# A change to a kernel

A Trainium2 kernel in raw Bass. Each change is traced through the code before it is run; then its result is given, and at the end why.

## The inputs

From the reference program:

~~~python
kernel_name = 'mk_gnn_ffn_d2_gnn_r32_990f7c'
~~~

The reference program's inputs, by name, type and shape:

~~~text
x: float32 [3125, 256]
src: int32 [53125]
dst: int32 [53125]
edge_weight: float32 [53125]
L0_gnn_W1: float32 [256, 1024]
L0_gnn_b1: float32 [1024]
L0_gnn_gamma: float32 [1024]
L0_gnn_beta: float32 [1024]
L0_gnn_W2: float32 [1024, 256]
L0_gnn_b2: float32 [256]
L0_ffn_router_w: float32 [8, 256]
L0_ffn_w1: float32 [8, 256, 256]
L0_ffn_b1: float32 [8, 256]
L0_ffn_w2: float32 [8, 256, 256]
L0_ffn_b2: float32 [8, 256]
L1_gnn_W: float32 [256, 512]
L1_gnn_b: float32 [256]
L1_ffn_gate_w: float32 [256, 16]
L1_ffn_gate_b: float32 [16]
L1_ffn_w1: float32 [16, 256, 512]
L1_ffn_b1: float32 [16, 512]
L1_ffn_w2: float32 [16, 512, 256]
L1_ffn_b2: float32 [16, 256]
L1_ffn_gamma: float32 [256]
L1_ffn_beta: float32 [256]
~~~

## The kernel

This version passes the check below. Parts that the changes do not touch are left out, as marked.

~~~python
import concourse.bass as bass
from concourse import mybir
from contextlib import ExitStack
fp32 = mybir.dt.float32
i32 = mybir.dt.int32
u32 = mybir.dt.uint32
ALU = mybir.AluOpType
ACT = mybir.ActivationFunctionType
AX = mybir.AxisListType
ds = bass.ds
N = 3125
D = 256
NE = 53125
P = 125
T = N // P
DC = D // 128
# ... lines 17 to 19 left out
WIN = KS * 128
GROUP = 6
GROUPS = KS // GROUP
ROUNDS = -(-NE // WIN)
NE_PAD = 25 * WIN
NE_LEN = NE_PAD + ROUNDS * WIN
NO_NODE = 1 << 20
REGION = -(-N // 128) * 128 + 128
U = 5
# ... lines 29 to 31 left out
def gnn_moe(nc, x, src, dst, edge_weight, L0_gnn_W1, L0_gnn_b1, L0_gnn_gamma, L0_gnn_beta, L0_gnn_W2,
            L0_gnn_b2, L0_ffn_router_w, L0_ffn_w1, L0_ffn_b1, L0_ffn_w2, L0_ffn_b2, L1_gnn_W, L1_gnn_b,
# ... lines 34 to 39 left out
    with ctx:
# ... lines 41 to 44 left out
        def sem(name):
            s = nc.alloc_semaphore(f"{name}_{stage[0]}")
            stage_sems.append(s)
            return s
        def end_stage():
            nc.clear_and_free_semaphores(list(stage_sems))
            stage_sems.clear()
            stage[0] += 1
            nc.all_engine_barrier()
# ... lines 54 to 56 left out
        dst_pad = dram("dst_pad", [NE_LEN], i32)
        ew_pad = dram("ew_pad", [NE_LEN])
        xn_dram = dram("xn_dram", [N, D])
        slots_in = dram("slots_in", [max(E0, E1) * REGION, D])
        slots_out = dram("slots_out", [SLOTS, D])
        xres = sb("xres", [P, T, D])
        tok = sb("tok", [P, T, D])
        arena = sb("arena", [128, 32768])
        work = sb("work", [128, 4096])
        def view(t, at, dims, parts=128):
            size = 1
            for d in dims:
                size *= d
            flat = t[0:parts, at:at + size]
            names = "abcd"[:len(dims)]
            if len(dims) == 1:
                return flat
            return flat.rearrange(f"p ({' '.join(names)}) -> p {' '.join(names)}",
                                  **{n: d for n, d in zip(names, dims)})
        h1T = view(arena, 0, [HC, N])
        ROWS = HC * N
        rows = view(arena, ROWS, [KS, D + 1])
        masks = view(arena, ROWS + KS * (D + 1), [KS, P])
        x3 = view(arena, 16384, [T, D], P)
        w1g = view(work, 0, [DC, HID])
        bn6 = view(work, 2048, [HC, T, 6])
        hT = view(work, 3248, [2 * DC, P])
        w2g = view(arena, ROWS, [HC, D])
        b2g_bc = view(arena, ROWS + HC * D, [D])
        gb_bc = view(work, 2304, [D])
        wT = view(arena, 16384 + T * D, [2 * DC, D])
        wraw = view(arena, ROWS, [DC, 2 * D])
        ident = sb("ident", [128, 128])
        ones = sb("ones", [128, 128])
        before = sb("before", [P, P])
# ... lines 92 to 98 left out
        eps = sb("eps", [128, 1])
        pad_i = view(arena, 5120, [179], 25).bitcast(i32)
        pad_z = view(arena, 5376, [179], 25)
# ... lines 102 to 114 left out
        degree = sb("degree", [P, T])
        rdegree = sb("rdegree", [P, T])
        mean_v = sb("mean_v", [P, T])
        mv = sb("mv", [P, T, 2])
        st6 = sb("st6", [P, T, 6])
        rstd = sb("rstd", [P, T])
# ... lines 121 to 124 left out
        vec_rows = view(arena, 4352, [128], VROWS)
        vecs = sb("vecs", [128, VROWS])
        b1g, gam, bet = (vecs[:, i * HC:(i + 1) * HC] for i in range(3))
        EB0, EB1 = 3 * HC, 3 * HC + E0 * F0 // 128
        gateb_bc = sb("gateb_bc", [128, E1])
        router = view(arena, 4608, [D], E0)
        gateT = [sb("gateT0", [128, DC, E0]), sb("gateT1", [128, DC, E1])]
        g_col = sb("g_col", [128, DC])
        i_first = sb("i_first", [1, 1], i32)
# ... lines 134 to 140 stand in the diff
                n[0] += 1
                ins.then_inc(s, 1)
                eng.wait_ge(s, n[0])
            link.count = n
            return link
# ... lines 146 to 170 stand in the diff
                act.dma_start(vec_rows[HC:2 * HC, :], L0_gnn_gamma.rearrange("(m p) -> m p", p=128)).then_inc(s_w, 16)
                act.dma_start(vec_rows[2 * HC:3 * HC, :], L0_gnn_beta.rearrange("(m p) -> m p", p=128)).then_inc(s_w, 16)
                act.dma_start(vec_rows[EB0:EB1, :], L0_ffn_b1.rearrange("e (c p) -> (e c) p", p=128)).then_inc(s_w, 16)
                act.dma_start(vec_rows[EB1:VROWS, :], L1_ffn_b1.rearrange("e (c p) -> (e c) p", p=128)).then_inc(s_w, 16)
                act.dma_start(router[:, :], L0_ffn_router_w).then_inc(s_w, 16)
                act.dma_start(w1g, L0_gnn_W1.rearrange("(c p) h -> p c h", p=128)).then_inc(s_wg, 16)
# ... lines 177 to 185 stand in the diff
                pool.memset(ident[:, :], 0.0).then_inc(s_const, 1)
                pool.memset(ones[:, :], 1.0).then_inc(s_const, 1)
                pool.memset(before[:, :], 1.0).then_inc(s_const, 1)
                pool.memset(eps[:, :], LN_EPS).then_inc(s_const, 1)
                pool.iota(node_row[:, :], [[1, P]], base=0, channel_multiplier=0,
                          allow_small_or_imprecise_dtypes=True).then_inc(s_const, 1)
# ... lines 192 to 199 left out
                pool.memset(degree[:, :], 0.0).then_inc(s_const, 1)
                pool.wait_ge(s_const, 13)
                pool.affine_select(out=ident[:, :], in_=ident[:, :], compare_op=ALU.not_equal, fill=1.0,
# ... lines 203 to 205 left out
            @block.tensor
            def _(pe):
                pe.wait_ge(s_const, 15)
                pe.wait_ge(s_w, 16 * 6)
                nc.tensor.transpose(psum[0][:, 0:VROWS], vec_rows[:, :], ident[0:VROWS, 0:VROWS])
                for c in range(DC):
                    last = nc.tensor.transpose(psum[1][:, c * E0:(c + 1) * E0], router[:, c * 128:(c + 1) * 128], ident[0:E0, 0:E0])
                last.then_inc(s_tr, 1)
                pe.wait_ge(s_cnt, 1)
                nc.tensor.matmul(psum[4][0:1, 0:T + 2], ones[0:P, 0:1], cols, start=True, stop=True).then_inc(s_tr, 1)
            @block.vector
            def _(dve):
# ... lines 218 to 231 stand in the diff
                link(nc.vector.tensor_copy(table[:, :], psum[4][0:1, 0:T + 2]))
                link(nc.vector.memset(table[:, T:T + 1], float(NE)))
                link(nc.vector.tensor_tensor(gaps[:, :], table[:, 1:T + 1], table[:, 0:T], ALU.subtract))
                link(nc.vector.tensor_reduce(scal[:, 0:1], gaps[:, :], AX.X, ALU.max))
                link(nc.vector.tensor_scalar(scal[:, 0:1], scal[:, 0:1], float(WIN), None, ALU.is_gt))
                link(nc.vector.tensor_scalar(scal[:, 1:2], table[:, T + 1:T + 2], 0.0, None, ALU.is_gt))
                link(nc.vector.tensor_tensor(scal[:, 2:3], scal[:, 0:1], scal[:, 1:2], ALU.max))
# ... lines 239 to 274 stand in the diff
            s_row = [sem(f"s_row{layer}_{j}") for j in range(KS)]
            s_local = sem(f"s_local{layer}"); s_mask = sem(f"s_mask{layer}"); s_used = sem(f"s_used{layer}")
            s_sum = sem(f"s_sum{layer}"); s_kept = sem(f"s_kept{layer}"); s_t = sem(f"s_t{layer}")
            s_ht = sem(f"s_ht{layer}"); s_proj = sem(f"s_proj{layer}"); s_post = sem(f"s_post{layer}")
            s_f = sem(f"s_f{layer}"); s_one = sem(f"s_one{layer}")
            s_nop = sem(f"s_nop{layer}"); s_nop2 = sem(f"s_nop2{layer}"); s_tmp = sem(f"s_tmp{layer}")
# ... lines 281 to 288 left out
            with nc.Block() as block:
# ... lines 290 to 295 left out
                @block.sync
                def _(sp):
                    def body(r, g, t, w, rb):
                        sp.wait_ge(s_used, CREDIT + (g - U + 1) * GROUPS)
                        if weighted:
                            sp.sem_inc(s_nop2, 1)
                            sp.wait_ge(s_t, U + g - U + 1)
                        sp.sem_inc(s_nop2, 1)
                        at = sp.value_load(starts[0:1, ds(t, 1)], min_val=0, max_val=NE)
                        at = sp.snap(at + r * WIN)
                        for to, frm in ((meta_src, src_pad), (meta_dst, dst_pad), (meta_ew, ew_pad)):
                            sp.dma_start(to[:, w, :], frm[ds(at, WIN)].rearrange("(p j) -> p j", j=KS)).then_inc(s_meta[w], 16)
                        if weighted:
                            sp.dma_start(fbuf[:, w, :], xn_dram[ds(t * P, P), :]).then_inc(s_meta[w], 16)
                    windows(sp, body)
                @block.gpsimd
                def _(pool):
                    nc.gpsimd.memset(rows[:, :, D:D + 1], 1.0).then_inc(s_one, 1)
                    nc.gpsimd.memset(tok[:, :, :], 0.0).then_inc(s_one, 1) if weighted else None
                    def body(r, g, t, w, rb):
                        pool.wait_ge(s_meta[w], (rb + 1) * META)
                        pool.sem_inc(s_nop, 1)
                        for j in range(KS):
                            if j % GROUP == 0:
                                pool.wait_ge(s_used, CREDIT + (g - 1) * GROUPS + j // GROUP + 1)
                                pool.sem_inc(s_nop, 1)
                            nc.gpsimd.indirect_dma_start(
                                out=rows[:, j, 0:D], out_offset=None, in_=xn_dram[:, :],
                                in_offset=bass.IndirectOffsetOnAxis(ap=meta_src[:, w, j:j + 1], axis=0)).then_inc(s_row[j], 16)
                    windows(pool, body)
                @block.vector
                def _(dve):
# ... lines 328 to 331 left out
                    def body(r, g, t, w, rb):
                        dve.wait_ge(s_meta[w], (rb + 1) * META)
                        nc.vector.tensor_scalar(dst_local[:, w, :], meta_dst[:, w, :], node_base[:, ds(t, 1)], None,
                                                ALU.subtract).then_inc(s_local, 1)
                        dve.wait_ge(s_local, g + 1)
                        for j in range(KS):
                            if j % GROUP == 0:
                                dve.wait_ge(s_used, CREDIT + (g - 1) * GROUPS + j // GROUP + 1)
                            if weighted:
                                m = nc.vector.tensor_scalar(masks[:, j, :], node_row[:, :], dst_local[:, w, j:j + 1],
                                                            meta_ew[:, w, j:j + 1], ALU.is_equal, ALU.mult)
# ... lines 343 to 352 left out
                        nc.vector.tensor_tensor(summed[:, w % 2, 0:D], acc[0:P, 0:D], tok[:, ds(t, 1), :],
                                                ALU.add).then_inc(s_sum, 1)
                        if not weighted:
                            nc.vector.tensor_tensor(degree[:, ds(t, 1)], acc[0:P, D:D + 1], degree[:, ds(t, 1)],
                                                    ALU.add).then_inc(s_sum, 1)
                            for q in range(2):
                                dve.wait_ge(s_proj, 2 * g + q + 1)
                                nc.vector.tensor_tensor(
                                    h1T[:, 4 * q:4 * q + 4, ds(t * P, P)],
                                    psum[4 + q][:, 0:4 * P].rearrange("p (m n) -> p m n", m=4),
                                    b1g[:, 4 * q:4 * q + 4].unsqueeze(2).broadcast_to([128, 4, P]), ALU.add).then_inc(s_post, 1)
                            for m in range(HC):
                                if m % 4 == 0:
                                    dve.wait_ge(s_post, ONE + 2 * g + m // 4 + 1)
                                last = nc.vector.bn_stats(bn6[:, m, ds(t, 1), :], h1T[:, m, ds(t * P, P)])
                        else:
                            dve.wait_ge(s_sum, ONE + g + 1)
                            nc.vector.tensor_scalar(hm[:, w % 2, :], summed[:, w % 2, 0:D], rdegree[:, ds(t, 1)], None,
                                                    ALU.mult).then_inc(s_post, 1)
                            dve.wait_ge(s_proj, g + 1)
                            nc.vector.tensor_tensor(relu_in[:, w % 2, :], psum[4 + w % 2][0:P, 0:D], gb_bc[0:P, :],
                                                    ALU.add).then_inc(s_tmp, 1)
                            dve.wait_ge(s_tmp, ONE + g + 1)
                            nc.vector.scalar_tensor_tensor(x3[:, ds(t, 1), :], relu_in[:, w % 2:w % 2 + 1, :], 0.0,
                                                           xres[:, ds(t, 1), :], ALU.max, ALU.add)
                    windows(dve, body)
                @block.tensor
                def _(pe):
# ... lines 381 to 384 left out
                    def body(r, g, t, w, rb):
# ... lines 386 to 398 left out
                        if not weighted:
                            for c in range(DC):
                                last = nc.tensor.transpose(psum[2][:, c * P:(c + 1) * P], summed[:, w % 2, c * 128:(c + 1) * 128],
                                                           ident[0:P, 0:P])
                            last.then_inc(s_t, 1)
                            pe.wait_ge(s_ht, g + 1)
                            pe.wait_ge(s_post, ONE + 2 * g)
                            for q in range(2):
                                for m in range(4):
                                    for c in range(DC):
                                        last = nc.tensor.matmul(psum[4 + q][:, m * P:(m + 1) * P],
                                                                w1g[:, c, (4 * q + m) * 128:(4 * q + m + 1) * 128],
                                                                hT[:, c, :], start=(c == 0), stop=(c == DC - 1))
                                last.then_inc(s_proj, 1)
                        else:
                            pe.wait_ge(s_post, ONE + g + 1)
                            pe.wait_ge(s_meta[w], (rb + 1) * META)
                            for c in range(2 * DC):
                                frm = fbuf[:, w, c * 128:(c + 1) * 128] if c < DC else hm[:, w % 2, (c - DC) * 128:(c - DC + 1) * 128]
                                last = nc.tensor.transpose(psum[2][:, c * P:(c + 1) * P], frm, ident[0:P, 0:P])
                            last.then_inc(s_t, 1)
                            pe.wait_ge(s_ht, g + 1)
                            pe.wait_ge(s_tmp, ONE + (g - 1 if w >= 1 else g))
                            for c in range(2 * DC):
                                last = nc.tensor.matmul(psum[4 + w % 2][0:P, 0:D], hT[:, c, :], wT[:, c, :],
                                                        start=(c == 0), stop=(c == 2 * DC - 1))
                            last.then_inc(s_proj, 1)
                    windows(pe, body)
                @block.scalar
                def _(act):
                    if weighted:
                        first = act.value_load(i_first[0:1, 0:1], min_val=0, max_val=N - 1)
                        act.dma_start(g_col[:, :], xn_dram[ds(first, 1), :].rearrange("a (c p) -> p (a c)", p=128),
                                      allow_slow_non_contiguous=True).then_inc(s_f, 16)
                        act.wait_ge(s_f, 16)
                    act.sem_inc(s_kept, ONE)
                    def body(r, g, t, w, rb):
                        act.wait_ge(s_sum, ONE + (g + 1) * (1 if weighted else 2))
                        nc.scalar.copy(tok[:, ds(t, 1), :], summed[:, w % 2:w % 2 + 1, 0:D]).then_inc(s_kept, 1)
                        if not weighted:
                            act.wait_ge(s_t, g + 1 + TC)
                            nc.scalar.copy(hT[:, 0:DC, :], psum[2][:, 0:DC * P].rearrange("p (c n) -> p c n", c=DC)).then_inc(s_ht, 1)
                        else:
                            act.wait_ge(s_t, g + 1 + TC)
                            nc.scalar.copy(hT[:, 0:DC, :], psum[2][:, 0:DC * P].rearrange("p (c n) -> p c n", c=DC))
                            for c in range(DC):
                                a = nc.scalar.activation(hT[:, DC + c, :], psum[2][:, (DC + c) * P:(DC + c + 1) * P], ACT.Copy,
                                                         scale=g_col[:, c:c + 1])
                            a.then_inc(s_ht, 1)
                    windows(act, body)
        def dispatch(layer, E, F, w1, w2, softmax_first):
            NT = moe_tiles(E)
            FC = F // 128
            B = T // U
            first = layer == 0
# ... lines 454 to 475 left out
            s_w2 = sem("s_w2"); s_wl = sem("s_wl"); s_bn = sem("s_bn"); s_bns = sem("s_bns"); s_norm = sem("s_norm")
            s_y = sem("s_y"); s_ycopy = sem("s_ycopy"); s_x = sem("s_x"); s_st = sem("s_st"); s_var = sem("s_var")
            s_sq = sem("s_sq"); s_rs = sem("s_rs"); s_tok = sem("s_tok"); s_lt = sem("s_lt"); s_lc = sem("s_lc")
            s_lg = sem("s_lg"); s_lgr = sem("s_lgr"); s_both = sem("s_both"); s_rank = sem("s_rank"); s_rkr = sem("s_rkr")
            s_pos = sem("s_pos"); s_total = sem("s_total"); s_own = sem("s_own"); s_top = sem("s_top"); s_shift = sem("s_shift")
            s_ex = sem("s_ex"); s_sc = sem("s_sc"); s_pad = sem("s_pad"); s_padrow = sem("s_padrow"); s_cum = sem("s_cum")
            with nc.Block() as block:
                @block.sync
                def _(sp):
                    if first:
                        sp.dma_start(w2g, L0_gnn_W2.rearrange("(m p) d -> p m d", p=128)).then_inc(s_w2, 16)
                        sp.dma_start(b2g_bc, L0_gnn_b2.partition_broadcast(128)).then_inc(s_w2, 16)
                        sp.wait_ge(s_w2, 32)
                    for e in range(E):
                        sp.dma_start(w1s[:, e * DC * F:(e + 1) * DC * F].rearrange("p (c f) -> p c f", c=DC),
                                     w1[e].rearrange("(c p) f -> p c f", p=128)).then_inc(s_wl, 16)
                    if not first:
                        sp.wait_ge(s_x, T)
                    for e in range(early):
                        sp.dma_start(w2s[:, e * FC * D:(e + 1) * FC * D].rearrange("p (c d) -> p c d", c=FC),
                                     w2[e].rearrange("(c p) d -> p c d", p=128)).then_inc(s_wl, 16)
                    sp.wait_ge(s_wl, 16 * (E + early))
                    sp.wait_ge(s_padrow, 1)
                    for e in range(E):
                        row = sp.value_load(pad_row[0:1, e:e + 1], min_val=e * REGION, max_val=e * REGION + N)
                        sp.dma_start(slots_in[ds(row, 128), :], zero_rows[:, :]).then_inc(s_pad, 16)
                    sp.wait_ge(s_pad, 16 * E)
                @block.scalar
                def _(act):
# ... lines 505 to 518 left out
                    def roots(b):
                        act.wait_ge(s_var, (b + 1) * U)
                        nc.scalar.activation(mean_v[:, b * U:(b + 1) * U], mv[:, b * U:(b + 1) * U, 1], ACT.Sqrt,
                                             bias=eps[0:P, :]).then_inc(s_sq, 1)
# ... lines 523 to 545 left out
                def _(pool):
                    for t in range(T):
                        if t % U == 0:
                            pool.wait_ge(s_pos, t // U + 1)
                        for k in range(2):
                            nc.gpsimd.indirect_dma_start(
                                out=slots_in[:, :], out_offset=bass.IndirectOffsetOnAxis(ap=pos_in[:, t, k:k + 1], axis=0),
                                in_=tok[:, t, :], in_offset=None).then_inc(s_sc, 16)
                    pool.wait_ge(s_sc, 16 * 2 * T)
                @block.tensor
                def _(pe):
                    def product(t):
                        if t >= 2:
                            pe.wait_ge(s_ycopy, t - 1)
                        for m in range(HC):
                            if t % U == 0:
                                pe.wait_ge(s_norm, t // U * HC + m + 1)
                            last = nc.tensor.matmul(psum[t % 2][0:P, 0:D], h1T[:, m, t * P:(t + 1) * P], w2g[:, m, :],
                                                    start=(m == 0), stop=(m == HC - 1))
                        last.then_inc(s_y, 1)
                    def logits(t):
# ... lines 567 to 570 left out
                        for c in range(DC):
                            last = nc.tensor.matmul(psum[4 + b % 2][0:P, (t % U) * E:(t % U + 1) * E], tT[:, t % 4, c, :],
                                                    gateT[layer][:, c, :], start=(c == 0), stop=(c == DC - 1))
                        last.then_inc(s_lg, 1)
                    def transposes_and_logits(b):
                        for t in range(b * U, (b + 1) * U):
# ... lines 577 to 579 left out
                            for c in range(DC):
                                last = nc.tensor.transpose(psum[2 + t % 2][:, c * P:(c + 1) * P], tok[:, t, c * 128:(c + 1) * 128],
# ... lines 582 to 586 left out
                    def ranks(b):
# ... lines 588 to 592 left out
                        last = nc.tensor.matmul(to, ones[0:P, 0:P], cum[:, b * U:(b + 1) * U, :].rearrange("p t e -> p (t e)"), start=False, stop=True)
# ... lines 594 to 618 left out
                def _(dve):
# ... lines 620 to 764 left out
        def experts_stage(layer, E, F, w1, w2, act_fn):
            NT = moe_tiles(E)
            FC = F // 128
            eb = EB0 if layer == 0 else EB1
            w1s, w2s, early = expert_weights(layer, E, F)
            _, _, _, _, tile_expert, tile_row, _ = routing(E)
            G = 8
            S = 4
            assert NT % G == 0 and G % S == 0
            xin = view(work, 0, [S, D])
# ... lines 775 to 777 left out
            s_xi = [sem(f"s_xi{layer}_{w}") for w in range(S)]
            s_yo = [sem(f"s_yo{layer}_{q}") for q in range(2)]
            s_xt = sem(f"s_xt{layer}"); s_xc = sem(f"s_xc{layer}"); s_h = sem(f"s_h{layer}"); s_hc = sem(f"s_hc{layer}")
            s_g = sem(f"s_g{layer}"); s_gc = sem(f"s_gc{layer}"); s_o2 = sem(f"s_o2{layer}"); s_oc = sem(f"s_oc{layer}")
            s_gb = sem("s_gb"); s_w2l = sem(f"s_w2l{layer}"); s_went = sem(f"s_went{layer}"); s_stored = sem(f"s_stored{layer}")
            with nc.Block() as block:
                def groups(eng, body, engine=None):
                    def step(i, more):
                        experts = []
                        if engine is not None:
                            _, experts = nc.values_load_multi_w_load_instructions(
# ... lines 789 to 794 left out
                def _(sp):
                    def load(n, slot):
                        row = sp.value_load(tile_row[0:1, ds(n, 1)], min_val=0, max_val=E * REGION - 128)
                        sp.dma_start(xin[:, slot, :], slots_in[ds(row, 128), :]).then_inc(s_xi[slot], 16)
                    for w in range(S):
                        load(w, w)
                    if layer == 1:
                        sp.dma_start(fbet_bc, L1_ffn_beta.partition_broadcast(128)).then_inc(s_gb, 16)
                        sp.dma_start(fgam_bc[:, :], L1_ffn_gamma.partition_broadcast(128)).then_inc(s_gb, 16)
# ... lines 804 to 816 left out
                @block.tensor
                def _(pe):
                    def x_transposes(i, w):
                        pe.wait_ge(s_xi[w % S], (i * (G // S) + w // S + 1) * 16)
                        for c in range(DC):
                            at = (w % 2) * D + c * 128
                            last = nc.tensor.transpose(psum[4 + w % S // 2][:, at:at + 128], xin[:, w % S, c * 128:(c + 1) * 128], ident[:, :])
                        last.then_inc(s_xt, 1)
# ... lines 825 to 829 left out
                    def body(i, experts, more):
                        def first_product(w):
                            pe.wait_ge(s_xc, i * (G // 2) + w // 2 + 1)
                            pe.wait_ge(s_gc, i * G + w + 1)
                            for c in range(DC):
                                last = nc.tensor.matmul(psum[w % S][:, 0:F], xT[:, w % S, c * 128:(c + 1) * 128],
                                                        w1s[:, ds(experts[w] * (DC * F) + c * F, F)], start=(c == 0), stop=(c == DC - 1))
                            last.then_inc(s_h, 1)
                        def hidden_transposes(w):
                            pe.wait_ge(s_hc, i * G + w + 1)
                            for c in range(FC):
                                last = nc.tensor.transpose(psum[w % S][:, c * 128:(c + 1) * 128], hN[:, w % 2, c * 128:(c + 1) * 128], ident[:, :])
                            last.then_inc(s_g, 1)
                        def second_product(w):
                            pe.wait_ge(s_gc, S + i * G + w + 1)
                            pe.wait_ge(s_oc, i * (G // 2) + w // 2 + 1)
                            for c in range(FC):
                                last = nc.tensor.matmul(psum[6 + w % S // 2][:, (w % 2) * D:(w % 2) * D + D],
                                                        hTt[:, w % 2, c * 128:(c + 1) * 128],
                                                        w2s[:, ds(experts[w] * (FC * D) + c * D, D)], start=(c == 0), stop=(c == FC - 1))
                            last.then_inc(s_o2, 1)
# ... lines 851 to 865 left out
                @block.scalar
                def _(act):
                    act.sem_inc(s_gc, S)
                    def body(i, experts, more):
                        for w in range(G):
                            act.wait_ge(s_g, 2 + i * G + w + 1)
                            act.wait_ge(s_o2, i * G + w + 1)
                            for c in range(FC):
                                last = nc.scalar.activation(hTt[:, w % 2, c * 128:(c + 1) * 128], psum[w % S][:, c * 128:(c + 1) * 128], act_fn,
                                                            bias=vecs[:, ds(experts[w] * FC + (eb + c), 1)])
                            last.then_inc(s_gc, 1)
                    groups(act, body, mybir.EngineType.Activation)
                @block.vector
                def _(dve):
                    dve.sem_inc(s_oc, 2)
                    if layer == 1:
                        dve.wait_ge(s_gb, 32)
                        nc.vector.tensor_tensor(xres[:, :, :], xres[:, :, :], fbet_bc[0:P, :].unsqueeze(1).broadcast_to([P, T, D]), ALU.add)
# ... lines 884 to 909 left out
                @block.gpsimd
                def _(pool):
                    pool.sem_inc(s_stored, 2)
                    def body(i, experts, more):
                        for q in range(G // 2):
                            pool.wait_ge(s_oc, 2 + i * (G // 2) + q + 1)
                            pool.sem_inc(s_went, 1)
                            pool.dma_start(slots_out[ds((i * (G // 2) + q) * 256, 256), :].rearrange("(w p) d -> p w d", w=2),
                                           y_out[:, q % 2, :, :]).then_inc(s_yo[q % 2], 16)
                            if q:
                                pool.wait_ge(s_yo[(q - 1) % 2], (i * (G // 4) + (q - 1) // 2 + 1) * 16)
                                pool.sem_inc(s_stored, 1)
                        pool.wait_ge(s_yo[1], (i + 1) * (G // 4) * 16)
                        pool.sem_inc(s_stored, 1)
                    groups(pool, body)
        def combine(layer, E, NT, b2):
            NQ = 10
            B = T // U
            first = layer == 0
            ygath = view(arena, 0, [NQ, D], P)
            part = view(arena, NQ * D, [2, D], P)
            b2e = view(work, 0, [D], E)
            combT = view(work, D, [4, P], 16)
            wts, pos, _, comb, _, _, _ = routing(E)
            s_b2 = sem("s_b2"); s_yg = [sem(f"s_yg{n}") for n in range(NQ)]
# ... lines 935 to 945 stand in the diff
                        sp.wait_ge(s_n, (b + 1) * U)
                        sp.dma_start(to[:, b * U:(b + 1) * U, :], tok[:, b * U:(b + 1) * U, :]).then_inc(s_io, 16)
                    sp.wait_ge(s_io, 16 * B)
                @block.gpsimd
                def _(pool):
                    for t in range(T):
                        for k in range(2):
                            n = 2 * t + k
                            if n >= NQ:
                                pool.wait_ge(s_c, (t - NQ // 2) * 2 + k + 1)
                            nc.gpsimd.indirect_dma_start(
                                out=ygath[:, n % NQ, :], out_offset=None, in_=slots_out[0:NT * 128, :],
# ... lines 958 to 963 stand in the diff
                            pe.wait_ge(s_cc, t - 1)
                        nc.tensor.transpose(psum[t % 2][0:E, 0:P], comb[:, t, :], ident[0:P, 0:P]).then_inc(s_ct, 1)
                        if t >= 4:
                            pe.wait_ge(s_c, (t - 4) * 2 + 1)
                        to = psum[2 + t % 4][0:P, 0:D]
                        nc.tensor.matmul(to, ident[0:P, 0:P], tok[:, t, :], start=True, stop=False)
                        if first:
                            nc.tensor.matmul(to, ident[0:P, 0:P], xres[:, t, :], start=False, stop=False)
                        pe.wait_ge(s_cc, t + 1)
                        nc.tensor.matmul(to, combT[0:E, t % 4, :], b2e, start=False, stop=True).then_inc(s_bb, 1)
                @block.scalar
                def _(act):
                    def copies(b):
                        for t in range(b * U, (b + 1) * U):
                            act.wait_ge(s_ct, t + 1)
                            if t >= 4:
                                act.wait_ge(s_bb, t - 3)
                            nc.scalar.copy(combT[0:E, t % 4, :], psum[t % 2][0:E, 0:P]).then_inc(s_cc, 1)
                    copies(0)
                    for b in range(B):
                        if b + 1 < B:
                            copies(b + 1)
                        act.wait_ge(s_var, (b + 1) * U)
                        nc.scalar.activation(mean_v[:, b * U:(b + 1) * U], mv[:, b * U:(b + 1) * U, 1], ACT.Sqrt,
                                             bias=eps[0:P, :]).then_inc(s_sq, 1)
                @block.vector
                def _(dve):
                    def add_rows(t):
                        for k in range(2):
# ... lines 993 to 998 left out
                            nc.vector.scalar_tensor_tensor(result[:, t, :] if k else part[:, t % 2, :], ygath[:, n % NQ, :],
                                                           wts[:, t, k:k + 1], part[:, t % 2, :] if k else psum[2 + t % 4][0:P, 0:D],
                                                           ALU.mult, ALU.add).then_inc(s_c, 1)
                        dve.wait_ge(s_c, 2 * t + 2)
                        nc.vector.bn_stats(st6[:, t, :], result[:, t, :]).then_inc(s_st, 1)
                        dve.wait_ge(s_st, t + 1)
                        nc.vector.bn_aggr(mv[:, t, :], st6[:, t, :]).then_inc(s_var, 1)
                    def normalise(b):
                        dve.wait_ge(s_sq, b + 1)
                        nc.vector.reciprocal(rstd[:, b * U:(b + 1) * U], mean_v[:, b * U:(b + 1) * U]).then_inc(s_rs, 1)
                        dve.wait_ge(s_rs, b + 1)
                        for n, t in enumerate(range(b * U, (b + 1) * U)):
                            if first:
                                nc.vector.tensor_scalar(tok[:, t, :], xres[:, t, :], mv[:, t, 0:1], rstd[:, t:t + 1],
                                                        ALU.subtract, ALU.mult).then_inc(s_n, 1)
                            else:
                                nc.vector.scalar_tensor_tensor(tok[:, t, :], tok[:, t, :], mv[:, t, 0:1], fgam_bc[0:P, :],
                                                               ALU.subtract, ALU.mult).then_inc(s_gain, 1)
                        if not first:
                            for t in range(b * U, (b + 1) * U):
# ... lines 1019 to 1024 stand in the diff
                        if b:
                            normalise(b - 1)
# ... lines 1027 to 1056 stand in the diff
        pad_row_all = sb("pad_row", [1, 16], i32)
        def routing(E):
            return (wts_all, pos_all, pos_in_all, comb_all[:, 0:T * E].rearrange("p (t e) -> p t e", e=E),
                    tile_expert_all, tile_row_all, pad_row_all)
        def expert_weights(layer, E, F):
            if layer == 0:
# ... lines 1063 to 1070 stand in the diff
        end_stage()
# ... lines 1072 to 1079 stand in the diff
        dispatch(1, E1, F1, L1_ffn_w1, L1_ffn_w2, False)
        end_stage()
        experts_stage(1, E1, F1, L1_ffn_w1, L1_ffn_w2, ACT.Relu)
        end_stage()
        combine(1, E1, moe_tiles(E1), L1_ffn_b2)
        end_stage()
_INS = ['x', 'src', 'dst', 'edge_weight', 'L0_gnn_W1', 'L0_gnn_b1', 'L0_gnn_gamma', 'L0_gnn_beta', 'L0_gnn_W2', 'L0_gnn_b2',
        'L0_ffn_router_w', 'L0_ffn_w1', 'L0_ffn_b1', 'L0_ffn_w2', 'L0_ffn_b2', 'L1_gnn_W', 'L1_gnn_b', 'L1_ffn_gate_w',
# ... lines 1088 to 1103 left out
~~~

## The check

Each version is built for the chip and then run in the instruction-level simulator with its race detector on. The run must end, and the outputs must be finite and agree with the reference within bounds. A version can fail by a data race, a semaphore race, a deadlock, NaN or inf, wrong values, a read of memory that it has not written, or a refusal by the build. The simulator fills memory that was never written with NaN and refuses most reads of bytes that still belong to an earlier tile.

## Change 1, to the kernel above

~~~diff
--- before.py
+++ after.py
@@ -134,7 +134,8 @@
         psum = [ctx.enter_context(nc.psum_tensor(f"bank{i}", [128, 512], fp32)) for i in range(8)]
         s_x = sem("s_x"); s_w = sem("s_w"); s_const = sem("s_const"); s_pad = sem("s_pad")
         s_dst = sem("s_dst"); s_tr = sem("s_tr"); s_dve = sem("s_dve"); s_cnt = sem("s_cnt")
-        s_wg = sem("s_wg")
+        s_wg = sem("s_wg"); s_next = sem("s_next"); s_dstb = sem("s_dstb")
+        s_st = sem("s_st"); s_var = sem("s_var"); s_sq = sem("s_sq"); s_n = sem("s_n"); s_xn = sem("s_xn")
         def chain(eng, s):
             n = [0]
             def link(ins):
@@ -146,25 +147,30 @@
         dst_a = view(arena, 2048, [NE // P], P).bitcast(i32)
         dst_b = view(arena, 2560, [NE // P], P).bitcast(i32)
         dst_f = view(arena, 3072, [NE // P], P)
-        lt = view(arena, 3584, [NE // P], P)
+        lt = view(arena, 6144, [2, NE // P], P)
         cols = view(arena, 4096, [T + 2], P)
         with nc.Block() as block:
             @block.sync
             def _(sp):
+                sp.dma_start(dst_a, dst.rearrange("(p c) -> p c", p=P)).then_inc(s_dst, 16)
+                sp.wait_ge(s_next, 1)
+                sp.dma_start(dst_b[0:P - 1, :], dst[1:1 + (P - 1) * (NE // P)].rearrange("(p c) -> p c", p=P - 1)).then_inc(s_dstb, 16)
+                sp.dma_start(dst_b[P - 1:P, 0:NE // P - 1], dst[1 + (P - 1) * (NE // P):NE].rearrange("(p c) -> p c", p=1)).then_inc(s_dstb, 16)
+                sp.dma_start(xres[:, :, :], x.rearrange("(t p) d -> p t d", p=P)).then_inc(s_x, 16)
                 sp.dma_start(dst_pad[0:NE].rearrange("(p c) -> p c", p=P), dst.rearrange("(p c) -> p c", p=P)).then_inc(s_pad, 16)
-                sp.dma_start(xres[:, :, :], x.rearrange("(t p) d -> p t d", p=P)).then_inc(s_x, 16)
                 sp.dma_start(src_pad[0:NE].rearrange("(p c) -> p c", p=P), src.rearrange("(p c) -> p c", p=P)).then_inc(s_pad, 16)
                 sp.dma_start(ew_pad[0:NE].rearrange("(p c) -> p c", p=P), edge_weight.rearrange("(p c) -> p c", p=P)).then_inc(s_pad, 16)
-                sp.dma_start(dst_a, dst.rearrange("(p c) -> p c", p=P)).then_inc(s_dst, 16)
                 sp.wait_ge(s_const, 3)
                 tail = lambda a: a[NE:NE_PAD].rearrange("(p c) -> p c", p=25)
                 sp.dma_start(tail(dst_pad), pad_i[:, :]).then_inc(s_pad, 16)
                 sp.dma_start(tail(src_pad), pad_z[:, :].bitcast(i32)).then_inc(s_pad, 16)
                 sp.dma_start(tail(ew_pad), pad_z[:, :]).then_inc(s_pad, 16)
+                xn_rows = xn_dram.rearrange("(t p) d -> p t d", p=P)
+                for b in range(T // U):
+                    sp.wait_ge(s_n, (b + 1) * U)
+                    sp.dma_start(xn_rows[:, b * U:(b + 1) * U, :], tok[:, b * U:(b + 1) * U, :]).then_inc(s_xn, 16)
                 sp.wait_ge(s_pad, 16 * 6)
-                sp.dma_start(dst_b, dst_pad[1:NE + 1].rearrange("(p c) -> p c", p=P)).then_inc(s_dst, 16)
-                sp.wait_ge(s_x, 16)
-                sp.wait_ge(s_dst, 32)
+                sp.wait_ge(s_xn, 16 * (T // U))
             @block.scalar
             def _(act):
                 act.dma_start(vec_rows[0:HC, :], L0_gnn_b1.rearrange("(m p) -> m p", p=128)).then_inc(s_w, 16)
@@ -177,9 +183,12 @@
                 act.dma_start(gateT[1][:, :, :], L1_ffn_gate_w.rearrange("(c p) e -> p c e", p=128)).then_inc(s_wg, 16)
                 act.dma_start(gateb_bc[:, :], L1_ffn_gate_b.partition_broadcast(128)).then_inc(s_wg, 16)
                 act.dma_start(i_first[:, :], src[0:1].rearrange("(a n) -> a n", a=1)).then_inc(s_wg, 16)
+                act.wait_ge(s_var, T)
+                nc.scalar.activation(mean_v[:, :], mv[:, :, 1], ACT.Sqrt, bias=eps[0:P, :]).then_inc(s_sq, 1)
                 act.wait_ge(s_wg, 16 * 4)
             @block.gpsimd
             def _(pool):
+                pool.memset(dst_b, NO_NODE).then_inc(s_next, 1)
                 pool.memset(pad_i[:, :], NO_NODE).then_inc(s_const, 1)
                 pool.memset(pad_z[:, :], 0.0).then_inc(s_const, 1)
                 pool.memset(zero_rows[:, :], 0.0).then_inc(s_const, 1)
@@ -218,14 +227,24 @@
                 link = chain(dve, s_dve)
                 dve.wait_ge(s_const, 15)
                 link(nc.vector.memset(cols, 0.0))
-                dve.wait_ge(s_dst, 32)
+                dve.wait_ge(s_dst, 16)
                 link(nc.vector.tensor_copy(dst_f, dst_a))
                 for t in range(1, T):
-                    link(nc.vector.tensor_scalar(lt, dst_f, float(t * P), None, ALU.is_lt))
-                    link(nc.vector.tensor_reduce(cols[:, t:t + 1], lt, AX.X, ALU.add))
-                link(nc.vector.tensor_copy(lt, dst_b))
-                link(nc.vector.tensor_tensor(lt, lt, dst_f, ALU.is_lt))
-                nc.vector.tensor_reduce(cols[:, T + 1:T + 2], lt, AX.X, ALU.add).then_inc(s_cnt, 1)
+                    dve.wait_ge(s_dve, max(link.count[0] - 1, 2))
+                    nc.vector.tensor_scalar(lt[:, t % 2, :], dst_f, float(t * P), 0.0, ALU.is_lt, ALU.add,
+                                            accum_out=cols[:, t:t + 1]).then_inc(s_dve, 1)
+                    link.count[0] += 1
+                dve.wait_ge(s_dstb, 32)
+                dve.wait_ge(s_dve, link.count[0])
+                link(nc.vector.tensor_copy(lt[:, 0, :], dst_b))
+                link(nc.vector.tensor_tensor(lt[:, 1, :], lt[:, 0, :], dst_f, ALU.is_lt))
+                nc.vector.tensor_reduce(cols[:, T + 1:T + 2], lt[:, 1, :], AX.X, ALU.add).then_inc(s_cnt, 1)
+                dve.wait_ge(s_x, 16)
+                for t in range(T):
+                    nc.vector.bn_stats(st6[:, t, :], xres[:, t, :]).then_inc(s_st, 1)
+                for t in range(T):
+                    dve.wait_ge(s_st, t + 1)
+                    nc.vector.bn_aggr(mv[:, t, :], st6[:, t, :]).then_inc(s_var, 1)
                 dve.wait_ge(s_tr, 2)
                 nc.vector.tensor_copy(vecs[:, :], psum[0][:, 0:VROWS])
                 nc.vector.tensor_copy(gateT[0][:, :, :], psum[1][:, 0:DC * E0].rearrange("p (c e) -> p c e", c=DC))
@@ -239,36 +258,11 @@
                 link(nc.vector.tensor_scalar(rounds[:, :], scal[:, 2:3], float(ROUNDS - 1), 1.0, ALU.mult, ALU.add))
                 link(nc.vector.tensor_scalar(scal[:, 3:4], scal[:, 2:3], -1.0, 1.0, ALU.mult, ALU.add))
                 link(nc.vector.tensor_scalar(starts[:, :], table[:, :], scal[:, 3:4], None, ALU.mult))
-        def layer_norm(tag, xin, xout, store, first=False, keep=None, affine=None):
-            s_st = sem(f"s_st{tag}"); s_var = sem(f"s_var{tag}"); s_n = sem(f"s_n{tag}"); s_io = sem(f"s_io{tag}")
-            with nc.Block() as block:
-                @block.vector
-                def _(dve):
-                    for t in range(T):
-                        nc.vector.bn_stats(st6[:, t, :], xin[:, t, :]).then_inc(s_st, 1)
-                    for t in range(T):
-                        dve.wait_ge(s_st, t + 1)
-                        nc.vector.bn_aggr(mv[:, t, :], st6[:, t, :]).then_inc(s_st, 1)
-                    dve.wait_ge(s_var, 1)
-                    nc.vector.reciprocal(rstd[:, :], mean_v[:, :]).then_inc(s_st, 1)
-                    dve.wait_ge(s_st, 2 * T + 1)
-                    for t in range(T):
-                        nc.vector.tensor_scalar(xout[:, t, :], xin[:, t, :], mv[:, t, 0:1], rstd[:, t:t + 1],
-                                                ALU.subtract, ALU.mult).then_inc(s_n, 1)
-                @block.scalar
-                def _(act):
-                    if keep is not None:
-                        nc.scalar.copy(keep[:, :, :], xin[:, :, :])
-                    act.wait_ge(s_st, 2 * T)
-                    nc.scalar.activation(mean_v[:, :], mv[:, :, 1], ACT.Sqrt, bias=eps[0:P, :]).then_inc(s_var, 1)
-                @block.sync
-                def _(sp):
-                    if store is not None:
-                        dst_v = store.rearrange("(t p) d -> p t d", p=P)
-                        for b in range(T // U):
-                            sp.wait_ge(s_n, (b + 1) * U)
-                            sp.dma_start(dst_v[:, b * U:(b + 1) * U, :], xout[:, b * U:(b + 1) * U, :]).then_inc(s_io, 16)
-                        sp.wait_ge(s_io, 16 * (T // U))
+                dve.wait_ge(s_sq, 1)
+                link(nc.vector.reciprocal(rstd[:, :], mean_v[:, :]))
+                for t in range(T):
+                    nc.vector.tensor_scalar(tok[:, t, :], xres[:, t, :], mv[:, t, 0:1], rstd[:, t:t + 1],
+                                            ALU.subtract, ALU.mult).then_inc(s_n, 1)
         def graph(layer):
             weighted = layer == 1
             s_meta = [sem(f"s_meta{layer}_{w}") for w in range(U)]
@@ -935,11 +929,16 @@
             s_ct = sem("s_ct"); s_cc = sem("s_cc"); s_bb = sem("s_bb"); s_c = sem("s_c")
             s_st = sem("s_st"); s_var = sem("s_var"); s_sq = sem("s_sq"); s_rs = sem("s_rs")
             s_n = sem("s_n"); s_gain = sem("s_gain"); s_io = sem("s_io")
+            s_v = sem("s_v"); s_vt = sem("s_vt"); s_vd = sem("s_vd")
             result = xres if first else tok
             with nc.Block() as block:
                 @block.sync
                 def _(sp):
                     sp.dma_start(b2e, b2).then_inc(s_b2, 16)
+                    if first:
+                        sp.dma_start(wraw, L1_gnn_W.rearrange("(o p) i -> p o i", p=128)).then_inc(s_v, 16)
+                        sp.dma_start(gb_bc, L1_gnn_b.partition_broadcast(128)).then_inc(s_v, 16)
+                        sp.wait_ge(s_v, 32)
                     sp.wait_ge(s_b2, 16)
                     to = (xn_dram if first else out).rearrange("(t p) d -> p t d", p=P)
                     for b in range(B):
@@ -958,6 +957,13 @@
                                 in_offset=bass.IndirectOffsetOnAxis(ap=pos[:, t, k:k + 1], axis=0)).then_inc(s_yg[n % NQ], 16)
                 @block.tensor
                 def _(pe):
+                    if first:
+                        pe.wait_ge(s_v, 32)
+                        for i in range(2 * DC):
+                            for o in range(DC):
+                                at = (i % 2) * D + o * 128
+                                last = nc.tensor.transpose(psum[6 + i // 2][:, at:at + 128], wraw[:, o, i * 128:(i + 1) * 128], ident[:, :])
+                        last.then_inc(s_vt, 1)
                     pe.wait_ge(s_b2, 16)
                     for t in range(T):
                         if t >= 2:
@@ -1019,6 +1025,13 @@
                                 dve.wait_ge(s_gain, t + 1)
                                 nc.vector.scalar_tensor_tensor(tok[:, t, :], tok[:, t, :], rstd[:, t:t + 1], xres[:, t, :],
                                                                ALU.mult, ALU.add).then_inc(s_n, 1)
+                    if first:
+                        nc.vector.tensor_scalar(rdegree[:, :], degree[:, :], 1.0, None, ALU.max).then_inc(s_vd, 1)
+                        dve.wait_ge(s_vd, 1)
+                        nc.vector.reciprocal(rdegree[:, :], rdegree[:, :])
+                        dve.wait_ge(s_vt, 1)
+                        for i in range(DC):
+                            nc.vector.tensor_copy(wT[:, 2 * i:2 * i + 2, :], psum[6 + i][:, :].rearrange("p (i o) -> p i o", i=2))
                     for b in range(B):
                         for t in range(b * U, b * U + 3):
                             add_rows(t)
@@ -1027,30 +1040,6 @@
                         for t in range(b * U + 3, (b + 1) * U):
                             add_rows(t)
                     normalise(B - 1)
-        def second_layer_start():
-            s_v = sem("s_v"); s_vt = sem("s_vt"); s_vd = sem("s_vd")
-            with nc.Block() as block:
-                @block.sync
-                def _(sp):
-                    sp.dma_start(wraw, L1_gnn_W.rearrange("(o p) i -> p o i", p=128)).then_inc(s_v, 16)
-                    sp.dma_start(gb_bc, L1_gnn_b.partition_broadcast(128)).then_inc(s_v, 16)
-                    sp.wait_ge(s_v, 32)
-                @block.tensor
-                def _(pe):
-                    pe.wait_ge(s_v, 32)
-                    for i in range(2 * DC):
-                        for o in range(DC):
-                            at = (i % 2) * D + o * 128
-                            last = nc.tensor.transpose(psum[2 + i // 2][:, at:at + 128], wraw[:, o, i * 128:(i + 1) * 128], ident[:, :])
-                    last.then_inc(s_vt, 1)
-                @block.vector
-                def _(dve):
-                    nc.vector.tensor_scalar(rdegree[:, :], degree[:, :], 1.0, None, ALU.max).then_inc(s_vd, 1)
-                    dve.wait_ge(s_vd, 1)
-                    nc.vector.reciprocal(rdegree[:, :], rdegree[:, :]).then_inc(s_vd, 1)
-                    dve.wait_ge(s_vt, 1)
-                    for b in range(DC):
-                        nc.vector.tensor_copy(wT[:, 2 * b:2 * b + 2, :], psum[2 + b][:, :].rearrange("p (i o) -> p i o", i=2))
         wts_all = sb("wts", [P, T, 2]); pos_all = sb("pos", [P, T, 2], i32); pos_in_all = sb("pos_in", [P, T, 2], i32)
         comb_all = sb("comb_all", [P, T * 16])
         tile_expert_all = sb("tile_expert", [1, 64], i32); tile_row_all = sb("tile_row", [1, 64], i32)
@@ -1063,8 +1052,6 @@
                 return view(arena, 27304, [E * DC * F]), view(arena, 0, [E * (F // 128) * D]), 0
             return view(arena, 0, [E * DC * F]), view(arena, E * DC * F, [E * (F // 128) * D]), 10
         end_stage()
-        layer_norm("a", xres, tok, xn_dram)
-        end_stage()
         graph(0)
         end_stage()
         dispatch(0, E0, F0, L0_ffn_w1, L0_ffn_w2, True)
@@ -1072,8 +1059,6 @@
         experts_stage(0, E0, F0, L0_ffn_w1, L0_ffn_w2, ACT.Gelu)
         end_stage()
         combine(0, E0, moe_tiles(E0), L0_ffn_b2)
-        end_stage()
-        second_layer_start()
         end_stage()
         graph(1)
         end_stage()
~~~

### Trace

1. The hunks in order.
 - Semaphores: `s_next`, `s_dstb`, `s_st`, `s_var`, `s_sq`, `s_n`, `s_xn` join the setup stage.
 - Views: `lt` moves to arena 6144, size [2, 425].
 - Setup sync: `dst_a` is loaded first; `dst_b` now comes from `dst` in two DMAs on `s_dstb`; `xn_dram` stores wait on `s_n`.
 - Setup scalar: a Sqrt into `mean_v`. Setup gpsimd: memset of `dst_b` on `s_next`.
 - Setup vector: the 24 counts use `accum_out`; then layer-norm statistics; later reciprocal and normalise into `tok`.
 - `layer_norm` is removed.
 - `combine`: if `first`, loads `wraw`, `gb_bc`; transposes into banks 6 and 7; vector makes `rdegree` and `wT`. `second_layer_start` is removed, with the call sites of both.

2. Shapes. N=3125, P=125, T=25, NE//P=425. Arena columns: `dst_a` 2048..2473, `dst_b` 2560..2985, `dst_f` 3072..3497, `cols` 4096..4123, `vec_rows` 4352..4480, `router` 4608..4864, `pad_i` 5120..5299, `pad_z` 5376..5555, `lt` 6144..6994. The left-out lines 102 to 114 and 121 to 124 may hold other views (`zero_rows`, `table`, `gaps`); whether one lies at 6144 is not printed. `w1g` is in `work`. Printed views are disjoint from `lt`.

3. `dst_b`: does every element get its value? Row p of `dst_b` must hold dst[1+425p .. 425p+425]. The first DMA covers 1..1+124*425, rows 0..123, 425 each: right. The second covers row 124, columns 0..423, from 1+52700=52701 to 53125: 424 elements. Element [124,424] stays `NO_NODE` = 2^20, as `dst_pad[NE]` used to be. The memset incs `s_next` on completion, and sync waits for 1 before the DMAs. The DMAs have disjoint destinations; each adds 16 and the wait is 32, a full count.

4. The memset on gpsimd writes an i32 view with 1<<20, as `pad_i` does in the same block. `pool.wait_ge(s_const, 13)` counts s_const only; the new memset uses `s_next`, so 13 and 15 are unaffected.

5. Counting loop. After memset and the copy, `s_dve` = 2 and count = 2. At t=1 the wait is max(1,2)=2; the instruction makes 3. At t=2 it waits max(2,2)=2, writes `lt[:,0]`; at t=3 count=4, waits 3, so the t=1 writer of `lt[:,1]` is complete. At t=24 count=25, waits 24; afterwards count=26. So each slot's writer two trips back is done. Columns `cols[:, t]` are distinct. `cols` memset was waited on by link (1).
 Waits on one engine's own semaphore: increments come in queue order from the vector engine, so value 3 means the t=1 instruction. The Trainium skill says the VectorE queue is strict FIFO. With `wait_ge(s_dve, 26)` after the loop, all is complete before `lt[:,0]` is reused.

6. `accum_out` semantics: `tensor_scalar(lt, dst_f, t*P, 0.0, is_lt, add, accum_out=...)`. Does the accumulator reduce by add? op1 is `ALU.add`, and the accumulator reduces with op1. If the reduction is add, a row count of up to 425 is exact in fp32. `accum_out` is fp32 [125,1] in SBUF. The Trainium skill describes the accumulator form of `tensor_scalar` as two instructions, the main one and an accumulator read; the completion increment then has to cover both. The skill does not say more. Operands are legal: single SBUF fp32 source, fp32 immediates.

7. `s_cnt`: PE waits 1, then reads `cols`. The final reduce incs `s_cnt`; in-order increments plus waits to 28 put all earlier `cols` writers before it. `link.count` is a list and the nested `link` uses `n[0]`; `link.count = n` aliases it, so `link.count[0] += 1` keeps later links right. Later `link` after the final reduce, which skips `s_dve`: count stays 28, consistent.

8. Statistics in setup. `dve.wait_ge(s_x, 16)` precedes `bn_stats` on `xres`; `s_x` gets one DMA. `s_st` to t+1 precedes each `bn_aggr`, `s_var` reaches 25. Scalar waits 25, reads `mv[:, :, 1]` and `eps`. Is `eps` ordered? It is written by pool under `s_const`; vector waited `s_const >= 15` at the start of its block and its `s_var` increments come after, so ordering passes transitively to scalar. `mean_v` then gives `s_sq` 1.
 Vector waits `s_sq` 1, links the reciprocal into `rstd`, so `rstd` is complete. Are `mv[:, t, 0:1]` reads on vector ordered after its own `bn_aggr`? `s_sq` follows `s_var` = 25, so yes.

9. Deadlock check. Sync: `dst_a`, wait `s_next` (pool's first instruction), then loads, `s_const >= 3`, pads, then `s_n` by 5s up to 25. Vector reaches the normalise after `s_cnt`, `s_x`, `s_tr` 2. PE gives `s_tr` 2 after `s_w` 96, `s_cnt`. Scalar issues all six `s_w` DMAs and the `s_wg` ones before waiting on `s_var`; printed lines show nothing blocking before that. `s_var` needs vector only through `s_x`. No cycle.
 Every load vector needs is issued before sync waits on `s_n`: `dst_a`, `dst_b`, `xres` precede. The pad wait `s_pad` 96 follows six issued DMAs. Good.

10. Is the `s_tr` count ordered? The PE increments 1 then 1 in order; vector waits 2. Unchanged.

11. `tok` and `xn_dram`: previously `layer_norm("a", xres, tok, xn_dram)`. Now the same, with the store of `tok` per batch of 5 and `s_xn` 16*5=80 waited. All DMAs are waited before `end_stage`. `dst_pad`, `src_pad`, `ew_pad` are covered by `s_pad` 96. `s_wg` 4*16 is waited by scalar after its Sqrt. `s_dst` 16 and `s_dstb` 32 are waited by vector. Does anything read `tok` or write it in setup otherwise? Only vector. `graph(0)` with `weighted` false does not memset `tok` on gpsimd and uses its layer-norm contents as the self term, as before.

12. Scalar's activation with `mean_v` [125,25] and bias `eps[0:P]`: same form as removed code and as `roots`. The ACT operand `mv[:, :, 1]` is strided, legal.

13. `combine(0)` memory. `ygath` = arena 0..2560, `part` 2560..3072. `wraw` = arena from ROWS = HC*N. `vecs` is split into HC columns per vector with `4*q` of two halves, so HC=8, ROWS=25000; `wraw` 25000..26024 (DC*2D=1024). `wT` = 16384+6400=22784..23808 (4*256). `b2e` work 0..256 on E parts, `combT` work 256..756, `gb_bc` work 2304..2560. No overlap among these.
 Are the arena areas live during combine(0)? Expert weights for layer 0 sit at 27304 and 0 and are used only in the earlier stages. Layer 1 expert weights are loaded in dispatch(1) and experts_stage(1). `fgam_bc` is used only in layer 1.

14. Survival through later stages: `wT` and `gb_bc` are read in graph(1). They formerly were written in `second_layer_start` right before graph(1); now earlier by one combine. Within combine nothing printed writes 22784..23808 or work 2304..2560. `rows` in graph(1) starts at 25000 and overlaps `wraw`, which is dead by then: PE finished before the stage barrier.

15. `degree` read in combine(0): written by graph(0), complete. `rdegree` first op incs `s_vd`, waited 1, then the in-place reciprocal has no increment. Readers are in graph(1), after the end of block and stage. `wT` copies also carry no increment. Within the block they are followed by instructions with waits on the same engine, and the former `wT` copies had no increment at block end either. Ordering by the block's end covers both; `end_stage` runs `all_engine_barrier` too.

16. PSUM banks in combine: `psum[t % 2]` banks 0, 1; `psum[2 + t % 4]` banks 2..5. New: `psum[6 + i // 2]`, i=0..3, banks 6 and 7. Each transpose fills 128 columns at `(i%2)*256 + o*128`, filling 512 columns. Vector reads bank 6+i after `s_vt` 1, whose increment is on the last transpose, and PE completes in order. No later PE use of 6 or 7. No collision.
 Content: for bank 6, columns (i,o) give W[o,i-chunk].T, and `wT[:, 2*i:2*i+2, :]` matches i index. The same layout as before.

17. DMA in combine(0): sync issues `b2e`, `wraw`, `gb_bc`, waits `s_v` 32, then `s_b2` 16. PE waits `s_v` 32 too, both full counts. Vector waits `s_vt` before any `add_rows`; PE reaches its loop independently, so no cycle: PE blocks at t=4 on `s_c` 1, and before that increment vector needs the transposes, the first gather and PE's `s_bb` of t=0, none of which stands behind that block. Gpsimd gathers up to 10 ahead.

18. Semaphores: `sem("s_v")` is created for both combines; in combine(1) unused but freed. Setup names carry `_{stage}`. `end_stage` count falls by two, balanced. In setup, `s_st` etc. are live concurrently with nothing of the same name.

19. `dst_b` is `bitcast(i32)`; `dst_b[0:P - 1, :]` and `dst_b[P - 1:P, 0:424]` are DMA operands, with a start partition of 124; the Trainium skill gives no start limit for DMA. The copy `lt[:, 0, :]` from i32 converts to fp32; 2^20 is exact.
 On the `is_lt` compare, [124,424]: 2^20 < dst is false, so no false unsorted flag.

20. Removed waits: sync's `s_x`, `s_dst` waits are taken over by vector. `s_pad` no longer guards `dst_b`. The arena tail views `pad_i` and `pad_z` are still waited before stage end.

21. Weighing. No fault follows from the printed lines. The riskiest new access is the `accum_out` write into `cols` read by the PE matmul, closed by `dve.wait_ge(s_dve, link.count[0])` and the later `s_cnt`. Second is `lt` at 6144, whose freedom depends on unprinted views. The forecast is a pass.

Verdict before the run: it passes the check (chance of passing: 83 in 100).

### Result

The version passed the check.

## Why change 1 passed

A near version failed with a data race:

~~~text
RaceCondition: Single-core race (core 0)
WRITE(arena) without proper synchronization with prior op WRITE(arena) which is DVE instruction #3, but this WRITE is only synchronized with DVE instructions through #2.
Prior Instruction I-129 : DVE TensorScalarPtr wait:S[s_dve_0]>=2 out=[dt.float32@arena_set+6569:[[32768, 125], [1, 425]], dt.float32@arena_set+4097:[[32768, 125], [1, 1]]] in=[dt.float32@arena_set+3072:[[32768, 125], [1, 425]], 125, 0] op0=AluOpType.is_lt reverse0=False op1=AluOpType.add reverse1=False apply_transpose=False is_tensor_scalar_addr=False is_scalar_tensor_tensor=False is_tensor_tensor_scan=False negate_second_output=False  update:S[s_dve_0]++1
[cut]
~~~

From that version to this one:

~~~diff
--- before.py
+++ after.py
@@ -231,8 +231,10 @@
                 link(nc.vector.tensor_copy(dst_f, dst_a))
                 for t in range(1, T):
+                    dve.wait_ge(s_dve, max(link.count[0] - 1, 2))
                     nc.vector.tensor_scalar(lt[:, t % 2, :], dst_f, float(t * P), 0.0, ALU.is_lt, ALU.add,
                                             accum_out=cols[:, t:t + 1]).then_inc(s_dve, 1)
                     link.count[0] += 1
                 dve.wait_ge(s_dstb, 32)
+                dve.wait_ge(s_dve, link.count[0])
                 link(nc.vector.tensor_copy(lt[:, 0, :], dst_b))
                 link(nc.vector.tensor_tensor(lt[:, 1, :], lt[:, 0, :], dst_f, ALU.is_lt))
~~~

The fragile place is the two-slot reuse of `lt` in the counting loop. `lt[:, t % 2, :]` is rewritten every second trip. Since `tensor_scalar` is no longer wrapped in `link`, the only wait it gets is the one written by hand.

After the `cols` memset and the `dst_f` copy, `s_dve` stands at 2. Trip 1 raises it to 3 and trip 2 to 4. At trip 3 the count is 4, so `dve.wait_ge(s_dve, max(link.count[0] - 1, 2))` waits for 3, which is trip 1's completion and the slot's last writer. At trip 24 it waits for 24, trip 22's value. `dve.wait_ge(s_dve, link.count[0])` then waits for 26 before `lt[:, 0, :]` is overwritten.

The near version lacks both waits. Its message names a prior write at `arena_set+6569`, which is 6144 + 425 (slot 1), with accumulator output at 4097, which is `cols` column 1: trip 1, DVE instruction #3. The later write was synchronized only through #2; it is cut off, and is likely trip 3. The deciding rule comes from the message: on the vector engine an earlier write needs a wait or an explicit drain before a second write of the same bytes. The second added wait alone was not run.

The trace in hindsight. The forecast was right. Step 5 decided it: it followed both slots of `lt`, found trip 3 waiting for 3 and the closing wait at 26, and those are the lines the near version lacked. Its values, arena ranges and bank numbers recount correctly, but at least two sentences are too wide. Step 2's "Printed views are disjoint from `lt`" holds only for the setup views it lists: `h1T`, at arena 0 to 25000, covers `lt`, harmlessly because it is first written in `graph(0)`. Step 9's "`s_var` needs vector only through `s_x`" leaves out the waits on `s_const`, `s_dst` and `s_dstb` that stand earlier in the vector block; none of them closes a cycle. Step 2 left open whether an unprinted view shares arena 6144 to 6994, and step 6 took the accumulator's reduction and its completion increment partly on trust. The pass shows for the simulator that neither did harm: no conflict was reported and the values agreed. Neither is shown for a chip.

To carry over. When a chained wait is dropped so that a few buffer slots that are only written can rotate on the vector engine, count the semaphore for each slot's previous writer and check that every rewrite, the first one after the loop included, waits for at least that value or stands behind an explicit drain.
